# A change to a kernel

A Trainium2 kernel in raw Bass. Each change is traced through the code before it is run; then its result is given, and at the end why.

## The inputs

From the reference program:

~~~python
kernel_name = 'mk_recurrent_d1_jaxref_r4_9406a7'
_drawn_inputs = setup_inputs
def setup_inputs(seed: int=0):
    np.random.seed(seed)
    _w = jnp.asarray
    def _L0_attn_setup():
        import jax, jax.numpy as jnp
        import numpy as np
        import math
        EMBED_DIM = 256
        NUM_HEADS = 16
        HEAD_DIM = EMBED_DIM // NUM_HEADS
        key = jax.random.key(seed)
        ks = jax.random.split(key, 5)
        B, S, D = (2, 512, EMBED_DIM)
        s = 1.0 / math.sqrt(D)
        x = jax.random.normal(ks[0], (B, S, D), dtype=jnp.float32)
        W_qkv = jax.random.normal(ks[1], (3 * D, D), dtype=jnp.float32) * s
        b_qkv = jax.random.normal(ks[2], (3 * D,), dtype=jnp.float32) * 0.01
        W_out = jax.random.normal(ks[3], (D, D), dtype=jnp.float32) * s
        b_out = jax.random.normal(ks[4], (D,), dtype=jnp.float32) * 0.01
        return {'x': x, 'W_qkv': W_qkv, 'b_qkv': b_qkv, 'W_out': W_out, 'b_out': b_out}
    _L0_attn_in = _L0_attn_setup()
    def _L0_ffn_setup():
        import jax, jax.numpy as jnp
        import numpy as np
        B, S, H = (2, 1024, 256)
        I = 128
        E = 8
        TOPK = 2
        NGROUP = 2
        TOPK_GROUP = 1
        ROUTED_SCALE = 1.0
        def _silu(x):
            return x * jax.nn.sigmoid(x)
        key = jax.random.key(seed)
        ks = jax.random.split(key, 9)
        def w(k, shape, s=0.05):
            return jax.random.normal(k, shape, dtype=jnp.float32) * s
        return {'hidden_states': jax.random.normal(ks[0], (B, S, H), dtype=jnp.float32), 'router_weight': w(ks[1], (E, H)), 'correction_bias': w(ks[2], (E,)), 'w_gate': w(ks[3], (E, H, I)), 'w_up': w(ks[4], (E, H, I)), 'w_down': w(ks[5], (E, I, H)), 'sw_gate': w(ks[6], (H, I)), 'sw_up': w(ks[7], (H, I)), 'sw_down': w(ks[8], (I, H))}
    _L0_ffn_in = _L0_ffn_setup()
    _d = {'L0_attn_x': _L0_attn_in['x'], 'L0_attn_W_qkv': _L0_attn_in['W_qkv'], 'L0_attn_b_qkv': _L0_attn_in['b_qkv'], 'L0_attn_W_out': _L0_attn_in['W_out'], 'L0_attn_b_out': _L0_attn_in['b_out'], 'L0_ffn_router_weight': _L0_ffn_in['router_weight'], 'L0_ffn_correction_bias': _L0_ffn_in['correction_bias'], 'L0_ffn_w_gate': _L0_ffn_in['w_gate'], 'L0_ffn_w_up': _L0_ffn_in['w_up'], 'L0_ffn_w_down': _L0_ffn_in['w_down'], 'L0_ffn_sw_gate': _L0_ffn_in['sw_gate'], 'L0_ffn_sw_up': _L0_ffn_in['sw_up'], 'L0_ffn_sw_down': _L0_ffn_in['sw_down']}
    _x0 = _d['L0_attn_x']
    _d['L0_attn_x'] = jax.random.normal(jax.random.fold_in(jax.random.key(seed), 1), (4, 2048, 256), dtype=_x0.dtype)
    del _x0
    return _d
def setup_inputs(seed=0):
    import zlib
    import numpy as np
    out = dict(_drawn_inputs(seed))
    spreads = {}
    factors = {'L0_attn_b_qkv': 35.608,
     'L0_attn_b_out': 44.359,
     'L0_ffn_correction_bias': 14.972,
     'L0_ffn_router_weight': 3.602}
    for name, (base, spread) in spreads.items():
        noise = np.random.default_rng([zlib.crc32(name.encode()), seed]).standard_normal(out[name].shape)
        drawn = base * np.exp(spread * noise) if base else spread * noise
        out[name] = jnp.asarray(drawn.astype(out[name].dtype))
    for name, factor in factors.items():
        out[name] = (out[name] * factor).astype(out[name].dtype)
    return out
~~~

## The kernel

This version passes the check below. Parts that the changes do not touch are left out, as marked.

~~~python
import collections
import itertools
from contextlib import ExitStack
import numpy as np
import concourse.bass as bass
from concourse import mybir
ALU = mybir.AluOpType
ACT = mybir.ActivationFunctionType
AX = mybir.AxisListType
RMAX = bass.bass_isa.ReduceOp.max
F32 = mybir.dt.float32
BF16 = mybir.dt.bfloat16
F16 = mybir.dt.float16
U16 = mybir.dt.uint16
I32 = mybir.dt.int32
P = 128
B, S, D = 4, 2048, 256
H, HD = 16, 16
E, I = 8, 128
NE = E + 1
BH = B * H
DC = D // P
TB = 512
NBLK = B * S // TB
BPB = S // TB
TT = TB // P
# ... lines 27 to 38 left out
TILE_IN = 256
TILES_IN = 2 * B * S // TILE_IN + E
SLOTS_IN = TILES_IN * TILE_IN
# ... lines 42 to 44 left out
GROUP = 4
# ... lines 46 to 52 left out
BIAS = 1 + 3 * HD
STEEP = 3
XS = 2.0 ** 11
VW = 32
# ... lines 57 to 65 left out
HALF = 64
REACH = (192, 256, 256, 320, 448, 576, 768, 1088)
UNDER = 48.0
SUMS = HD + 1
def bf16_parts(a):
    parts, rest = [], np.asarray(a, np.float32)
    for _ in range(3):
        part = (rest.view(np.uint32) & np.uint32(0xFFFF0000)).view(np.float32)
        parts.append(part)
        rest = (rest - part).astype(np.float32)
    return parts
def f16_parts(a):
    parts, rest = [], np.asarray(a, np.float32)
    for _ in range(3):
        part = rest.astype(np.float16)
        parts.append(part.astype(np.float32))
# ... lines 82 to 91 left out
    whole = lambda c: not diag - P < c < diag
# ... lines 93 to 112 left out
    chunks, steps, at = [], [], {}
# ... lines 114 to 149 left out
def constants():
    slope = np.power(np.float32(2), np.float32(8) * -np.arange(H, dtype=np.float32) / np.float32(H)).astype(np.float32)
    pos = np.arange(S, dtype=np.float32)
    hi, lo = np.floor(pos / P) * P, pos % P
    ones = np.ones(S, np.float32)
    q_rows = np.zeros((H, RS, S), np.float32)
    k_rows = np.zeros((H, R0, S), np.float32)
# ... lines 157 to 161 left out
    j, k = np.arange(TB, dtype=np.float32), np.arange(P, dtype=np.float32)
    side = np.ones((ROWS, 1), np.float32)
    side[:RB] = -1.0
    head_of = np.zeros((P, DC, H), np.float32)
    for c in range(DC):
        head_of[np.arange(P), c, 8 * c + np.arange(P) // HD] = 1.0
    low = (np.arange(E)[None, :] < np.arange(E)[:, None]).astype(np.float32)
    q_const = np.zeros((H, RS + 2, S), np.float16)
    k_const = np.zeros((H, RS + 2, S), np.float16)
    for h in range(H):
        for n, part in enumerate(f16_parts(slope[h:h + 1] * np.float32(SLOPE_AT))):
            q_const[h, 4 * n:4 * n + 4] = [part * ones, part * ones, hi * POS_AT, lo * POS_AT]
            k_const[h, 4 * n:4 * n + 4] = [hi * POS_AT, lo * POS_AT, -part * ones, -part * ones]
    past = np.arange(P)[None].astype(np.float64) - np.arange(P)[:, None]
    decay = np.zeros((P, H, P), np.float32)
    for h in range(H):
        decay[:, h, :] = np.exp(-np.float64(slope[h]) * (np.abs(past) if h < STEEP else 2 * np.maximum(past, 0)))
    turn = np.ones((P, 1), np.float32)
    turn[BIAS:BIAS + RB] = turn[HALF + BIAS:HALF + BIAS + RB] = -1.0
    head_sum = np.zeros((P, DC, VW), np.float32)
    head_sum[:, :, 0:H] = head_of
    limit = np.full((H, KT, KT), 2.0 ** 42, np.float32)
    tiles_off = np.abs(np.arange(KT)[:, None] - np.arange(KT)[None])
# ... lines 185 to 188 left out
    return {
        "q_rows": as_bf16(q_rows).reshape(H * RS, S),
        "k_rows": as_bf16(k_rows).reshape(H * R0, S),
        "fold": (-2 * np.maximum(j[None] - k[:, None], 0)).astype(np.float32),
        "slopes": np.tile(slope[None], (P, 1)),
        "side": side,
        "head_of": head_of,
        "chosen": (np.arange(P) % VW == HD).astype(np.float32).reshape(P, 1),
        "lower": np.tile(low.reshape(1, E, E), (P, 1, 1)),
        "ident": np.eye(P, dtype=np.float32),
        "q_const": q_const,
        "k_const": k_const,
        "k_shift": np.full((H, S), SHIFT_AT_K, np.float16),
        "turn": turn,
        "spread": as_bf16(np.tile(np.ascontiguousarray(np.transpose(head_of, (2, 1, 0))).reshape(1, H, DC * P), (3, 1, 1))).reshape(3 * H, DC * P),
        "head_sum": as_bf16(head_sum),
        "decay": decay,
# ... lines 206 to 212 stand in the diff
        "limit": (limit * np.float32(SCORE)).astype(np.float32),
    }
class Room:
    def __init__(self, nc, ctx, tag, keep):
        self.nc, self.ctx, self.tag, self.held = nc, ctx, tag, keep["held"]
    def sb(self, name, shape, dt=F32):
        return self.ctx.enter_context(self.nc.sbuf_tensor(f"{name}_{self.tag}", shape, dt))
    def ps(self, name, shape, dt=F32):
        return self.ctx.enter_context(self.nc.psum_tensor(f"{name}_{self.tag}", shape, dt))
    def sem(self, name):
        handle = self.nc.alloc_semaphore(name=f"{name}_{self.tag}")
        self.held.append(handle)
        return handle
class Steps:
    def __init__(self, engine, sem, per):
        self.engine, self.sem, self.per = engine, sem, per
    def begin(self, turn):
# ... lines 230 to 236 left out
def tokens_stage(nc, a, keep):
    gate_all = keep["gate_all"]
    with ExitStack() as ctx:
# ... lines 240 to 283 left out
        stat, logits = keep["stat"], keep["logits"]
# ... lines 285 to 356 left out
        block_rows = lambda rows, j: rows[j * TB:(j + 1) * TB, :].rearrange("(t p) d -> p t d", p=P)
        with nc.Block() as block:
            @block.sync
            def _(sp):
                def load_x(j):
                    sp.dma_start(x_raw[:, j % 3], block_rows(x_rows, j)).then_inc(x_in[j % 3], 16)
                def store_parts(j, ks):
                    b, g = divmod(j, BPB)
                    cols = slice(g * TB, (g + 1) * TB)
                    for k in ks:
                        m = ORDER[k]
                        first = b * H + 8 * (m % DC)
                        dst = (q_stack if m < DC else k_stack)[first:first + 8, :, cols]
                        sp.wait_ge(part1, 4 * j + k + 1)
                        sp.wait_ge(part2, 4 * j + k + 1)
                        for n, part in enumerate((0, 0, 1) if m < DC else (0, 1, 0)):
                            sp.dma_start(dst[:, n * HD + 1:(n + 1) * HD + 1, :], parts[:, k, part, :]).then_inc(parts_out[k], 16)
# ... lines 374 to 391 left out
                def load_ahead(j):
                    if j == AHEAD:
# ... lines 394 to 397 left out
                        sp.wait_ge(const_in, 16 * 3 * B)
                        load_head(sp, keep, 0)
                    elif j == AHEAD + 1:
                        for dst, src in ((keep["turn"], a["turn"]), (keep["decay"], a["decay"])):
                            sp.dma_start(dst[:], src).then_inc(keep["consts_in"], 16)
# ... lines 403 to 407 left out
                with nc.allow_non_contiguous_dma(reason="512 biases, once"):
                    for group, sem in ((first_loads, raw_in), (loads, loaded)):
                        for dst, src in group:
                            sp.dma_start(dst, src).then_inc(sem, 16)
                load_x(1)
                load_x(2)
                for dst, src in expert_loads:
                    sp.dma_start(dst, src).then_inc(raw_e_in, 16)
                for b in range(B):
# ... lines 417 to 441 left out
                sp.wait_ge(const_in, 16 * 3 * B)
# ... lines 443 to 545 left out
            def _(act):
                def high(n, dst, src):
                    nc.scalar.activation(dst, src, ACT.Copy, scale=scale[:, n:n + 1]).then_inc(w_high, 1)
                def size(dst, src):
                    nc.scalar.activation(dst, src, ACT.Abs).then_inc(sized, 1)
# ... lines 551 to 556 left out
                def high_experts(k):
                    c, n = PIECES[k]
                    act.wait_ge(scaled, 2)
                    high(3, w_gu[:, 0, c, n, 0:E, :], raw_gu[:, c, n, 0:E, :])
# ... lines 561 to 574 left out
                def take_logits(j):
                    act.wait_ge(logit_mm, j + 1)
                    nc.scalar.activation(logits[:, j * TT:(j + 1) * TT, :].rearrange("p t e -> p (t e)"), GU[:, 3, 0:TT * E],
# ... lines 578 to 616 left out
                high(0, w_qkv[:, 0], raw_qkv)
                high(1, w_r[:, 0], raw_r)
                take_xT(0)
                high(2, w_gu[:, 0, :, :, E, :], raw_gu[:, :, :, E, :])
# ... lines 621 to 648 left out
                nc.scalar.activation(logits[:].rearrange("p t e -> p (t e)"), logits[:].rearrange("p t e -> p (t e)"), ACT.Sigmoid)
                nc.scalar.activation(spare[:], one[:], ACT.Exp)
            @block.vector
            def _(dve):
# ... lines 653 to 659 left out
                def scales(lo, hi, n):
# ... lines 661 to 663 left out
                    once(v.tensor_scalar(top.bitcast(I32), top.bitcast(I32), mask, None, ALU.bitwise_and))
# ... lines 665 to 783 left out
def store_head(engine, keep, n, sems):
    par, width = n % 2, block_of(n % H)
    weighted = keep["weighted"].rearrange("(n r) s -> n r s", r=HD)
    dst = weighted[n].rearrange("r (j g c) -> r g j c", g=BPB, c=width)
    line = keep["sums"][n + H:n + H + 1, :].rearrange("o (j g c) -> o g j c", g=BPB, c=width)
    for g in range(BPB):
        rows = keep["out"][par][VW * g:VW * g + SUMS, :]
        engine.dma_start(dst[:, g], rows[0:HD].rearrange("r (j c) -> r j c", c=width)).then_inc(sems[par], 16)
        engine.dma_start(line[:, g], rows[HD:SUMS].rearrange("r (j c) -> r j c", c=width)).then_inc(sems[par], 16)
def store_inverse(engine, keep, b, sem):
    for n in range(3):
        dst = keep["turned"][(3 * b + n) * H:(3 * b + n + 1) * H, :].rearrange("h (e c) -> (h e) c", c=D)
        engine.dma_start(dst, keep["recip_parts"][:, n, :]).then_inc(sem, 16)
def load_block(engine, a, keep, j, o, x, block_in):
# ... lines 798 to 803 left out
    rows = a["x"].rearrange("b s d -> (b s) d")[j * TB:(j + 1) * TB, :]
    engine.dma_start(x, rows.rearrange("(t p) d -> p t d", p=P)).then_inc(block_in, 16)
def invert(dve, v, keep, b):
    recip, sums, parts, least, most = keep["recip"], keep["sums_in"], keep["recip_parts"], keep["least"], keep["most"]
    at = Steps(dve, keep["inverted"], 6)
# ... lines 809 to 820 left out
def load_head(engine, keep, n):
    par = n % 2
    for dst, stack in ((keep["K"][par], keep["k_stack"]), (keep["Q"][par], keep["q_stack"])):
        rows = stack[n * HALF:(n + 1) * HALF, :]
        for half in range(2):
            engine.dma_start(dst[HALF * half:HALF * (half + 1), :], rows).then_inc(keep["stacks_in"][par], 16)
# ... lines 827 to 832 left out
def attend_stage(nc, a, keep):
# ... lines 834 to 841 left out
    ENDS = [*itertools.accumulate(c.width for c in CHUNKS * B)]
# ... lines 843 to 847 left out
    for g in range(NS * B):
# ... lines 849 to 855 left out
    FF_GAPS = iter((NC * b + st.chunks[0], s % 2) for b in range(B) for s, st in enumerate(STEPS) if len(st.chunks) > 1
                   and FF_FROM * BATCH <= 100 * ENDS[NC * b + st.chunks[0]])
    ff_gap = lambda side: next(c for c, par in FF_GAPS if par == side)
    FF_AT = [{part: ff_gap(side) for part, side in FF_SIDES.items()} for i in range(TILES_IN)]
    FF_TILES = {part: {FF_AT[i][where] + later: i for i in range(TILES_IN)} for part, (where, later) in FF_PARTS.items()}
# ... lines 861 to 867 left out
    NT = NBLK * TT
    GROUPS = 2 * NT // GROUP
    last_of = lambda c: STEPS[CHUNKS[c].step].chunks[-1]
    ROUTE_AT = [c for c in range(ROUTE_FROM, NC) if (c % 3 == 0 if CHUNKS[c].head < 4 else CHUNKS[c].head > 6 or c == last_of(c))]
    GAPS = [st.chunks[0] for st in STEPS if len(st.chunks) > 1]
    LIST_AT = [next(c for c in GAPS if c >= LIST_FROM + GROUP * (g + 1) + 2) for g in range(GROUPS)]
    assert len(set(LIST_AT)) == GROUPS
    with ExitStack() as ctx:
        r = Room(nc, ctx, "att", keep)
        Q, V_raw, decay, turn, ident = (keep[n] for n in ("Q", "V_raw", "decay", "turn", "ident"))
        K = [[keep["K"][n], r.sb(f"K{n}_turned", [P, S], F16)] for n in range(2)]
        V = [r.sb(f"V{n}", [P, KT, VW]) for n in range(2)]
        probs = [r.sb(f"probs{n}", [P, S]) for n in range(ROOMS)]
        out = keep["out"]
        sums, recip, recip_parts = keep["sums_in"], keep["recip"], keep["recip_parts"]
        least, most = keep["least"], keep["most"]
        limit = keep["o"][0:H, 3, 1, 0:KT * KT].rearrange("p (i k) -> p i k", k=KT)
        pair = keep["o"][0:H, 3, 1, KT * KT:KT * KT + 3 * B * KT].rearrange("p (n b t) -> p n b t", n=3, b=B)
        room, product, square = (keep["o"][0:H, n].rearrange("p c n -> p (c n)").rearrange("p (b i k) -> p b i k", b=B, k=KT) for n in range(3))
        within = keep["within"]
# ... lines 888 to 900 stand in the diff
        in_tile, listed_rows = (early[:, 2 * GROUP * 208 + n * 2 * TILES_IN:2 * GROUP * 208 + (n + 1) * 2 * TILES_IN] for n in range(2))
        w = early[:, 0:3 * WROW].rearrange("p (n k) -> p n k", k=WROW)
        xs = early[:, 3 * WROW:3 * WROW + 4 * D].rearrange("p (n t d) -> p n t d", t=2, d=D)
        free = 3 * WROW + 4 * D
        xT = early[:, free:free + DC * TILE_IN].bitcast(F16).rearrange("p (s c n) -> p s c n", s=2, c=DC)
        hid = early[:, free + DC * TILE_IN:free + (DC + 1) * TILE_IN]
        ys = r.sb("ys", [P, 2, 2, D])
        F = r.ps("F", [P, TB])
        lower = r.sb("lower", [P, E, E])
        b_c = r.sb("b_c", [P, E])
        starts = r.sb("starts", [P, TILES_IN])
        lane = r.sb("lane", [P, 1])
        later = r.sb("later", [P, P], BF16)
        every = r.sb("every", [P, P], BF16)
        scratch = [keep["o"][:, u, c].rearrange("p (t e) -> p t e", e=E) for u in range(BPB) for c in range(DC)]
        rank, comb, slot, pick, same, *run = scratch[:7]
        score = keep["logits"][:]
        choice = xs.rearrange("p n t d -> p (n t d)")[:, 0:NT * E].rearrange("p (t e) -> p t e", e=E)
        duo = ys[:].rearrange("p n t d -> p (n t d)")[:, 0:NT * 12].rearrange("p (t k) -> p t k", k=6)
        beside = ys[:].rearrange("p n t d -> p (n t d)")[:, NT * 12:NT * 16]
        group = beside[:, 0:NT * 2]
        gmask = beside[:, NT * 2:NT * 4].rearrange("p (t k) -> p t k", k=2)
        beat = early[:, 0:3 * WROW].bitcast(BF16)[:, 0:NT * E * E].rearrange("p (t e f) -> p t e f", e=E, f=E)
        behind = early[:, free + TILES_IN * E:free + TILES_IN * E + 3 * NT]
        wsum = behind[:, 0:NT]
        spot = behind[:, NT:3 * NT].rearrange("p (n t) -> p n t", n=2)
        th = r.sb("th", [P, TILE_IN])
        chosen = th[:].bitcast(BF16).rearrange("p (t e) -> p t e", e=E)
        size = r.sb("size", [P, E])
        size_int = r.sb("size_int", [P, E], I32)
# ... lines 931 to 933 left out
        past = early[:, 3 * WROW + 4 * D:3 * WROW + 4 * D + TILES_IN * E].rearrange("p (i e) -> p i e", e=E)
        expert = r.sb("expert", [P, TILES_IN])
# ... lines 936 to 951 left out
        spotted, listed, order_step, order_ready = r.sem("spotted"), r.sem("listed"), r.sem("order_step"), r.sem("order_ready")
# ... lines 953 to 957 left out
        ys_out = [r.sem(f"ys_out{n}") for n in range(2)]
        mix_in = [r.sem(f"mix_in{n}") for n in range(4)]
# ... lines 960 to 963 left out
        per_token = lambda t: t.unsqueeze(1).broadcast_to([P, NT, E])
        per_choice = lambda t: t.unsqueeze(2).broadcast_to([P, NT, E])
        route_loads = [(limit, a["limit"]), (lower[:], a["lower"]), (starts[:], a["starts"]), (lane[:], a["lane"]), (lanes[:], a["lanes"]),
                       (places[:], a["places"]), (tile_of[:], a["tile_of"]),
# ... lines 968 to 973 left out
        pairs = fetched
        PRODUCTS = [(c, wp, xp) for c in range(DC) for wp, xp in ((0, 0), (0, 1), (1, 0))]
        w_of = lambda i, part, c, n: w[:, i % 3, 0:WGU].bitcast(F16)[:, ((part * DC + c) * 2 + n) * I:((part * DC + c) * 2 + n + 1) * I]
        with nc.Block() as block:
            @block.sync
            def _(sp):
# ... lines 980 to 988 left out
                for dst, src in route_loads:
                    sp.dma_start(dst, src).then_inc(route_loaded, 16)
# ... lines 991 to 1008 left out
                sp.wait_ge(recip_out, 48 * (B - 1))
                for n in range(2):
                    sp.dma_start(keep["inverse"][0:3 * H, n, :], keep["turned"][3 * H * n:3 * H * (n + 1), :]).then_inc(keep["inverse_in"][n], 16)
                sp.dma_start(keep["spread"][:].bitcast(U16).rearrange("k c p -> k (c p)"), a["spread"]).then_inc(keep["w_o_in"], 16)
                sp.dma_start(keep["w_o"][:], a["wT_out"].rearrange("(c p) n -> p c n", p=P)).then_inc(keep["w_o_in"], 16)
                sp.wait_ge(mixed, NT)
                for u in range(BPB):
                    load_block(sp, a, keep, u, keep["o"][:, u], keep["x"][:, u], keep["block_in"][u])
                sp.wait_ge(o_out[0], 128 * (BH // 2))
                sp.wait_ge(o_out[1], 128 * (BH // 2 - 1))
            @block.gpsimd
            def _(pool):
                index = lambda ap: bass.IndirectOffsetOnAxis(ap=ap, axis=0)
                def load_tile(i):
                    if i > 2:
                        pool.wait_ge(ff_down, i - 2)
                    nc.gpsimd.indirect_dma_start(w[:, i % 3, :], None, keep["w_rows"], index(keep["owner"][:, i:i + 1])).then_inc(w_in[i % 3], 16)
                    if i > 1:
                        pool.wait_ge(ff_turned, i - 1)
                    for t in range(2):
# ... lines 1029 to 1043 stand in the diff
                load_tile(1)
                for i in range(TILES_IN):
                    if i + 2 < TILES_IN:
# ... lines 1047 to 1053 stand in the diff
            def _(pe):
                def scores(b, c):
                    chunk = CHUNKS[c]
                    h, par = chunk.head, chunk.head % 2
                    if c == FIRST_CHUNK[h]:
                        pe.wait_ge(stacks_in[par], 64 * (b * (H // 2) + h // 2 + 1))
                        pe.wait_ge(k_turned, b * H + h + 1)
                    if b > 0 or c >= SLOTS:
                        pe.wait_ge(expd, NC * b + c + 1 - SLOTS)
                    todo = [[(off + x0 - q0, k, x0, x1, side) for x0, x1, side in pieces(h, q0, q1, k)] for _, off, k, q0, q1 in chunk.runs]
                    for turn in itertools.zip_longest(*todo):
                        for bank, piece in enumerate(turn):
                            if piece is None:
                                continue
                            off, k, x0, x1, side = piece
                            rows = slice(HALF * bank, HALF * bank + (BIAS if side is None else HALF))
                            at = bank * TB + off
                            mm = pe.matmul(SC[:, (NC * b + c) % SLOTS, at:at + x1 - x0], K[par][side or 0][rows, k * P:(k + 1) * P],
                                           Q[par][rows, x0:x1], start=True, stop=True)
# ... lines 1073 to 1105 left out
                def list_group(g):
                    pe.wait_ge(spotted, g + 1)
                    for k in range(GROUP):
                        mark = marks[:, g % 2, k]
                        mm = pe.matmul(F[:, 0:4 * TILES_IN], mark[:, 0:P], mark[:, P:P + 4 * TILES_IN], start=(g == 0 and k == 0),
                                       stop=(g == GROUPS - 1 and k == GROUP - 1), skip_group_check=True)
                    mm.then_inc(listed, 1)
                def turn_tile(i):
# ... lines 1114 to 1116 left out
                    for c in range(DC):
                        for t in range(2):
                            at = c * TILE_IN + t * P
                            mm = pe.transpose(F[:, at:at + P], xs[:, i % 2, t, c * P:(c + 1) * P], ident[:])
                    mm.then_inc(ff_turned, 1)
                def gate_up(i, n):
# ... lines 1123 to 1127 left out
                    for k, (c, wp, xp) in enumerate(PRODUCTS):
                        mm = pe.matmul(F[:, n * TILE_IN:(n + 1) * TILE_IN], w_of(i, wp, c, n), xT[:, xp, c, :], start=(k == 0), stop=(k == len(PRODUCTS) - 1))
# ... lines 1130 to 1138 left out
                for b in range(B):
                    for s in range(NS):
                        for c in STEPS[s].chunks:
                            if c + SLOTS < NC:
                                scores(b, c + SLOTS)
                            elif b < B - 1:
# ... lines 1145 to 1147 left out
                            if b == 0 and c in LIST_AT:
                                list_group(LIST_AT.index(c))
# ... lines 1150 to 1163 left out
            def _(act):
                def gate_tanh(i):
# ... lines 1166 to 1168 left out
                    nc.scalar.activation(th[:], F[:, 0:TILE_IN], ACT.Tanh, scale=halve[:, 0:1]).then_inc(ff_tanh, 1)
                for b in range(B):
# ... lines 1171 to 1182 left out
            def _(dve):
# ... lines 1184 to 1211 left out
                        dve.wait_ge(recip_out, 48 * b)
                    else:
                        dve.wait_ge(extreme, 1)
                    yield from invert(dve, v, keep, b)
                def take_tile(i):
                    dve.wait_ge(ff_turned, i + 1)
                    if i > 0:
                        dve.wait_ge(ff_gu, 2 * i)
                    flat = xT[:, 0].rearrange("p c n -> p (c n)")
                    v.tensor_scalar(flat, F[:], XS, None, ALU.mult).then_inc(xT_high, 1)
                    dve.wait_ge(xT_high, i + 1)
                    v.scalar_tensor_tensor(out=xT[:, 1].rearrange("p c n -> p (c n)"), in0=F[:], scalar=XS, in1=flat,
                                           op0=ALU.mult, op1=ALU.subtract).then_inc(xT_ready, 1)
                def take_order():
                    dve.wait_ge(listed, GROUPS)
                    v.tensor_copy(in_tile, F[:, 0:2 * TILES_IN]).then_inc(order_step, 1)
                    dve.wait_ge(order_step, 1)
# ... lines 1229 to 1235 stand in the diff
                    if i > 0:
                        dve.wait_ge(ff_down, i)
                    v.scalar_tensor_tensor(out=hid[:], in0=th[:], scalar=1.0, in1=F[:, 0:TILE_IN],
                                           op0=ALU.add, op1=ALU.mult).then_inc(ff_half, 1)
                    dve.wait_ge(ff_half, i + 1)
                    v.scalar_tensor_tensor(out=hid[:], in0=F[:, TILE_IN:2 * TILE_IN], scalar=halve[:, 1:2], in1=hid[:],
                                           op0=ALU.mult, op1=ALU.mult).then_inc(ff_hid, 1)
# ... lines 1243 to 1252 stand in the diff
                            dve.wait_ge(half_mixed, t + 1)
                        v.scalar_tensor_tensor(out=acc, in0=pairs[:, t % 4, n, :], scalar=keep["share"][:, n, t:t + 1], in1=acc,
                                               op0=ALU.mult, op1=ALU.add).then_inc(sem, 1)
                def guard():
                    wide = [H, B, KT, KT]
                    of_query = lambda n: pair[:, n].unsqueeze(3).broadcast_to(wide)
                    of_key = lambda n: pair[:, n].unsqueeze(2).broadcast_to(wide)
                    dve.wait_ge(peaks_in, 48)
                    steps(v.tensor_tensor(room, limit.unsqueeze(1).broadcast_to(wide), of_query(2), ALU.subtract))
                    yield
                    steps(v.tensor_tensor(product, of_query(0), of_key(1), ALU.mult))
                    yield
                    steps(v.tensor_scalar(product, product, 1.05, None, ALU.mult))
                    yield
                    steps(v.tensor_tensor(square, room, room, ALU.mult))
                    yield
# ... lines 1269 to 1276 left out
                def route():
# ... lines 1278 to 1293 left out
                    at(v.tensor_tensor(gmask[:, :, 1:2], g2[:, :, 0:1], g2[:, :, 1:2], ALU.is_lt))
                    yield
                    for g in range(2):
                        ins = v.tensor_tensor(choice[:, :, 4 * g:4 * g + 4], choice[:, :, 4 * g:4 * g + 4],
                                              gmask[:, :, g:g + 1].broadcast_to([P, NT, 4]), ALU.mult)
                    at(ins)
                    yield
                    for e in range(E - 1):
                        mine, rest = choice[:, :, e:e + 1].broadcast_to([P, NT, E - 1 - e]), choice[:, :, e + 1:E]
                        v.tensor_tensor(beat[:, :, e + 1:E, e], mine, rest, ALU.is_ge)
                        yield
                        at(v.tensor_tensor(beat[:, :, e, e + 1:E], mine, rest, ALU.is_lt))
                        yield
                    for q in range(8):
                        some = slice(q * NT // 8, (q + 1) * NT // 8)
                        at(v.tensor_reduce(rank[:, some, :], beat[:, some], AX.X, ALU.add))
                        yield
                    v.tensor_scalar(chosen[:], rank, 1.5, None, ALU.is_lt).then_inc(marked, 1)
                    at(v.scalar_tensor_tensor(out=comb, in0=rank, scalar=1.5, in1=score, op0=ALU.is_lt, op1=ALU.mult))
# ... lines 1313 to 1326 left out
                    while d < NT:
                        v.tensor_copy(run[1 - par][:, 0:d, :], run[par][:, 0:d, :])
                        at(v.tensor_tensor(run[1 - par][:, d:NT, :], run[par][:, d:NT, :], run[par][:, 0:NT - d, :], ALU.add))
                        yield
                        par, d = 1 - par, 2 * d
                    at(v.tensor_scalar(size[:], run[par][:, NT - 1, :], TILE_IN - 1.0, None, ALU.add))
                    at(v.tensor_copy(size_int[:], size[:]))
                    at(v.tensor_scalar(size_int[:], size_int[:], -TILE_IN, None, ALU.bitwise_and))
                    at(v.tensor_copy(size[:], size_int[:]))
                    yield
                    at(v.tensor_tensor(ahead[:], lower[:], size[:].unsqueeze(1).broadcast_to([P, E, E]), ALU.mult))
                    at(v.tensor_reduce(base[:], ahead[:], AX.X, ALU.add))
                    at(v.tensor_tensor(end[:], base[:], size[:], ALU.add))
                    yield
                    dve.wait_ge(prefixed, 2)
                    at(v.tensor_tensor(slot, run[par], prefix, ALU.add))
                    yield
                    at(v.tensor_tensor(slot, slot, per_token(base[:]), ALU.add))
                    yield
                    at(v.tensor_scalar(pick, rank, 1.5, 2.0 ** 20, ALU.is_ge, ALU.mult))
                    yield
                    at(v.tensor_tensor(pick, pick, slot, ALU.add))
                    yield
                    at(v.tensor_reduce(spot[:, 0, :], pick, AX.X, ALU.min))
                    yield
                    at(v.scalar_tensor_tensor(out=pick, in0=rank, scalar=1.5, in1=slot, op0=ALU.is_lt, op1=ALU.mult))
                    yield
# ... lines 1354 to 1361 stand in the diff
                    yield
                    at(v.tensor_tensor(past, starts[:].unsqueeze(2).broadcast_to([P, TILES_IN, E]),
                                       end[:].unsqueeze(1).broadcast_to([P, TILES_IN, E]), ALU.is_ge))
                    yield
                    at(v.tensor_reduce(expert[:], past, AX.X, ALU.add))
                    yield
                    at(v.tensor_scalar(expert[:], expert[:], E - 1.0, float(P), ALU.min, ALU.mult))
                    at(v.tensor_scalar(expert[:], expert[:], lane[:], None, ALU.add))
                    v.tensor_copy(keep["owner"][:], expert[:]).then_inc(routed, 1)
                    yield
                    for n in range(2):
                        at(v.tensor_tensor(same, slot, per_choice(spot[:, n, :]), ALU.is_equal))
                        yield
                        at(v.tensor_tensor(same, same, comb, ALU.mult))
                        yield
                        at(v.tensor_reduce(keep["share"][:, n, :], same, AX.X, ALU.add))
                        yield
                    at.end()
                def listing():
                    for g in range(GROUPS):
                        if g > 1:
                            dve.wait_ge(listed, g - 1)
                        for k in range(GROUP):
                            t, n = divmod(GROUP * g + k, 2)
                            mark = marks[:, g % 2, k]
# ... lines 1387 to 1393 stand in the diff
                dve.wait_ge(consts_in, 32)
                turn_k(0)
                for n in range(2):
                    ins = v.memset(V[n][:], 1.0)
                ins.then_inc(v_ones, 1)
                dve.wait_ge(v_ones, 1)
                for n in range(2):
                    stage_v(n)
                routing, guarding, marking = route(), guard(), listing()
                inverting = [reciprocals(b) for b in range(B - 1)]
                v.memset(least[:], 1.0)
                v.memset(most[:], 1.0).then_inc(extreme, 1)
                undo = keep["undo"][:, 3:4]
                v.tensor_scalar(halve[:, 0:1], undo, 0.5, None, ALU.mult)
                v.scalar_tensor_tensor(out=halve[:, 1:2], in0=undo, scalar=0.5, in1=undo, op0=ALU.mult, op1=ALU.mult)
                for n in range(BH):
                    b, h = divmod(n, H)
# ... lines 1411 to 1439 left out
def deliver_stage(nc, a, keep, out_dram):
# ... lines 1441 to 1444 left out
    with ExitStack() as ctx:
# ... lines 1446 to 1474 left out
        block_rows = lambda rows, j: rows[j * TB:(j + 1) * TB, :].rearrange("(t p) d -> p t d", p=P)
        with nc.Block() as block:
            @block.sync
            def _(sp):
                def load_inverse(b):
                    rows = keep["turned"][3 * b * H:3 * (b + 1) * H, :]
                    sp.dma_start(inverse[0:3 * H, b % 2, :], rows).then_inc(inverse_in[b % 2], 16)
# ... lines 1482 to 1490 left out
                sp.dma_start(sums[:], keep["sums"][B * H:(B + 1) * H, :].rearrange("h (e c) -> (h e) c", c=D)).then_inc(sums_in, 16)
                for j in range(AHEAD, NBLK):
                    sp.wait_ge(done, j - AHEAD + 1)
                    load(j)
                    if j == AHEAD + 2:
                        sp.wait_ge(spread_mm, BPB)
                        load_inverse(2)
                        sp.wait_ge(inverted, 6 * B)
                        store_inverse(sp, keep, B - 1, inverse_out)
# ... lines 1500 to 1575 left out
            def _(dve):
# ... lines 1577 to 1604 left out
                for j in range(NBLK):
# ... lines 1606 to 1608 left out
                    if j == 2:
                        dve.wait_ge(sums_in, 16)
                        for _ in invert(dve, v, keep, B - 1):
# ... lines 1612 to 1614 left out
                v.tensor_scalar(keep["redo"][0:1, :], G[0:1, D:D + 1], P + H - 0.5, None, ALU.is_lt)
def general_tokens_stage(nc, a, keep):
    x_all, gate_all = keep["x_all"], keep["gate_all"]
    with ExitStack() as ctx:
# ... lines 1619 to 1724 left out
        for c in range(DC):
            rows = slice(c * P, (c + 1) * P)
            for n, (w, sw) in enumerate((("w_gate", "sw_gate"), ("w_up", "sw_up"))):
                gu_loads += [(raw_gu[:, c, n, 0:E, :], a[w][:, rows, :].rearrange("e p i -> p e i")),
                             (raw_gu[:, c, n, E, :], a[sw][rows, :])]
# ... lines 1730 to 1744 left out
        with nc.Block() as block:
            @block.sync
            def _(sp):
                def load_x(j):
                    sp.dma_start(x_all[:, bass.ds(j * TT, TT), :], x_rows[bass.ds(j * TB, TB), :].rearrange("(t p) d -> p t d", p=P)).then_inc(x_in, 16)
                def store_parts(b, g):
                    j = b * BPB + g
                    for k, m in enumerate(ORDER):
                        dst = (q_parts if m < DC else k_parts)[bass.ds(b * H + 8 * (m % DC), 8), :, :, g * TB:(g + 1) * TB]
# ... lines 1754 to 1756 left out
                        for n in range(3):
                            sp.dma_start(dst[:, n], parts[:, k % 2, n, :]).then_inc(parts_out[k % 2], 16)
# ... lines 1759 to 1766 left out
                with nc.allow_non_contiguous_dma(reason="512 biases, once"):
                    for group, sem in ((first_loads, raw_in), (gu_loads[:4], raw_gu_in[0]), (gu_loads[4:], raw_gu_in[1]), (loads, loaded)):
                        for dst, src in group:
                            sp.dma_start(dst, src).then_inc(sem, 16)
                with sp.Fori(0, B - 1) as b:
# ... lines 1772 to 1775 left out
                for g in range(BPB):
                    if g < BPB - 1:
                        sp.wait_ge(turned, (B - 1) * BPB + g + 1)
                        load_x((B - 1) * BPB + g + 1)
                    store_parts(B - 1, g)
# ... lines 1781 to 1897 left out
            def _(act):
                def high(n, dst, src):
                    nc.scalar.activation(dst, src, ACT.Copy, scale=scale[:, n:n + 1]).then_inc(w_high, 1)
                def size(dst, src):
                    nc.scalar.activation(dst, src, ACT.Abs).then_inc(sized, 1)
# ... lines 1903 to 1952 left out
                high(0, w_qkv[:, 0], raw_qkv)
                high(1, w_r[:, 0], raw_r)
                take_xT(0, 0)
                act.wait_ge(scaled, 2)
                for c in range(DC):
                    high(2, w_gu[:, 0, c].rearrange("p w e i -> p (w e i)"), flat_gu(c))
# ... lines 1959 to 1964 left out
            def _(dve):
# ... lines 1966 to 1973 left out
                def scales(lo, hi, n):
# ... lines 1975 to 1977 left out
                    once(v.tensor_scalar(top.bitcast(I32), top.bitcast(I32), mask, None, ALU.bitwise_and))
# ... lines 1979 to 1986 left out
                def tile_of(j, t):
                    return x_all[:, bass.ds(j * TT + t, 1), :].rearrange("p o d -> p (o d)")
                def ln_stats(j):
                    ln.begin(j)
                    dve.wait_ge(x_in, 16 * (j + 1))
                    for t in range(TT):
                        last = v.bn_stats(stats[:, t, :], tile_of(j, t))
# ... lines 1994 to 1999 left out
                def ln_apply(j):
                    dve.wait_ge(std_ready, j + 1)
                    ln(v.reciprocal(rstd[:], std[:]))
                    for t in range(TT):
                        ins = v.tensor_scalar(x[:, t, :], tile_of(j, t), mv[:, t, 0:1], rstd[:, t:t + 1], ALU.subtract, ALU.mult)
                    ins.then_inc(xn_ready, 1)
                    ln.end()
                def rivals(j):
# ... lines 2008 to 2016 left out
                    step(v.tensor_tensor(gmask[:, :, 1:2], g2[:, :, 0:1], g2[:, :, 1:2], ALU.is_lt))
# ... lines 2018 to 2024 left out
                    step(v.tensor_tensor(tie[:], other, me, ALU.is_equal))
                def weights(j):
# ... lines 2027 to 2029 left out
                    step(v.scalar_tensor_tensor(out=comb[:], in0=rank[:], scalar=1.5, in1=score[:], op0=ALU.is_lt, op1=ALU.mult))
# ... lines 2031 to 2119 left out
                for c in range(DC):
                    dve.wait_ge(w_high, 2 + c + 1)
                    low = w_gu[:, 1, c].rearrange("p w e i -> p (w e i)")
                    high = w_gu[:, 0, c].rearrange("p w e i -> p (w e i)")
                    v.scalar_tensor_tensor(out=low, in0=flat_gu(c), scalar=scale[:, 2:3], in1=high,
# ... lines 2125 to 2137 left out
def general_load_stacks(engine, a, keep, n, Q, K, sem, shifted=True):
# ... lines 2139 to 2144 left out
    at = R0
    for part in range(3):
        rows = (3 - part) * HD
        engine.dma_start(Q[at:at + rows, :], q[bass.ds(first, rows), :]).then_inc(sem, 16)
        same = k[bass.ds(first + part * HD, HD), :].unsqueeze(0).broadcast_to([3 - part, HD, S])
        engine.dma_start(K[at:at + rows, :], same).then_inc(sem, 16)
        at += rows
LOADS = 16 * 9
def general_attention_stage(nc, a, keep, tag):
    SLOT, BACK = ring_slots()
    with ExitStack() as ctx:
# ... lines 2156 to 2191 left out
        with nc.Block() as block:
            @block.sync
            def _(sp):
# ... lines 2195 to 2205 left out
                for dst, src in ((side[:], a["side"]), (fold[:], a["fold"]), (slopes[:], a["slopes"]), (chosen[:], a["chosen"])):
                    sp.dma_start(dst, src).then_inc(loaded, 16)
# ... lines 2208 to 2302 left out
            def _(dve):
# ... lines 2304 to 2330 left out
                def body(i, last, first=False):
                    for par in range(2):
                        n, more = 2 * i + par, par == 0 or not last
                        for kt in range(2, KT):
                            fold_bias(n, par, kt)
                            if not (first and par == 0):
                                if kt in QUARTER_AT:
                                    reciprocals(n - 1, 1 - par, QUARTER_AT.index(kt))
# ... lines 2339 to 2372 left out
                steps(v.tensor_scalar(keep["redo"][0:1, :], SC[0:1, 0, 0, 0:1], BPB - 0.5, None, ALU.is_lt))
                steps.end()
def general_maximum_stage(nc, a, keep):
    with ExitStack() as ctx:
# ... lines 2377 to 2393 left out
        with nc.Block() as block:
# ... lines 2395 to 2398 left out
            def _(act):
                for dst, src in ((fold[:], a["fold"]), (slopes[:], a["slopes"]), (side[:], a["side"]), (ident[:], a["ident"])):
                    act.dma_start(dst, src).then_inc(loaded, 16)
# ... lines 2402 to 2455 left out
def general_output_stage(nc, a, keep, out_dram):
    x_all, gate_all = keep["x_all"], keep["gate_all"]
    with ExitStack() as ctx:
# ... lines 2459 to 2472 left out
        with nc.Block() as block:
            @block.sync
            def _(sp):
                sp.dma_start(w_o[:], a["wT_out"].rearrange("(c p) n -> p c n", p=P)).then_inc(loaded, 16)
                with sp.Fori(0, B) as b:
# ... lines 2478 to 2484 left out
            def _(act):
                with act.Fori(0, B) as b:
# ... lines 2487 to 2490 left out
                for u in range(BPB):
                    act.wait_ge(stored[u], 16 * (B + 1))
            @block.tensor
            def _(pe):
                pe.wait_ge(loaded, 16)
                with pe.Fori(0, B) as b:
# ... lines 2497 to 2506 left out
            def _(dve):
# ... lines 2508 to 2515 left out
                                          gate_all[:, bass.ds(j * TT, TT), :], ALU.mult))
                    v.tensor_tensor(yy, yy, x_all[:, bass.ds(j * TT, TT), :], ALU.add).then_inc(done, 1)
                dve.sem_inc(done, BPB)
                for u in range(BPB):
                    dve.sem_inc(stored[u], 16)
                with dve.Fori(0, B) as b:
                    steps.begin(b)
                    for g in range(BPB):
                        finish(b, g)
                    steps.end()
def build(nc, a, out):
    with ExitStack() as ctx:
        scratch = lambda name, shape, dt: nc.dram_tensor(name, shape, dt).ap()
        hold = lambda name, shape, dt=F32: ctx.enter_context(nc.sbuf_tensor(name, shape, dt))
        keep = {
            "held": [],
# ... lines 2532 to 2538 stand in the diff
            "sums": scratch("sums", ((B + 1) * H, S), F32),
            "turned": scratch("turned", (B * 3 * H, S), BF16),
            "weighted": scratch("weighted", (BH * HD, S), F32),
            "stats": scratch("stats", (3 * VW, NBLK * TT), F32),
            "q_parts": scratch("q_parts", (BH * 3 * HD, S), BF16),
            "k_parts": scratch("k_parts", (BH * 3 * HD, S), BF16),
            "values": scratch("values", (BH * P, KT * HD), F32),
            "shifts": scratch("shifts", (BH * RC, S), BF16),
            "heads": scratch("heads", (BH * P, TB), F32),
            "recips": scratch("recips", (BH * BPB, TB), F32),
        }
        with ExitStack() as fast:
            pass_on = lambda name, shape, dt=F32: fast.enter_context(nc.sbuf_tensor(name, shape, dt))
            keep |= {
                "stat": pass_on("stat", [P, NBLK, TT]),
                "undo": pass_on("undo", [P, 4]),
                "logits": pass_on("logits", [P, NBLK * TT, E]),
                "share": pass_on("share", [P, 2, NBLK * TT]),
                "place": pass_on("place", [P, 2, NBLK * TT], I32),
# ... lines 2558 to 2563 left out
                "owner": pass_on("owner", [P, TILES_IN], I32),
# ... lines 2565 to 2607 left out
def kernel(**inputs):
# ... lines 2609 to 2614 left out
    a = {k: nc.dram_tensor(f"in_{k}", v.shape, mybir.dt.from_np(v.dtype), kind="ExternalInput").ap()
         for k, v in arrays.items()}
    out = nc.dram_tensor("out", (B, S, D), F32, kind="ExternalOutput").ap()
# ... lines 2618 to 2620 left out
~~~

## The check

Each version is built for the chip and then run in the instruction-level simulator with its race detector on. The run must end, and the outputs must be finite and agree with the reference within bounds. A version can fail by a data race, a semaphore race, a deadlock, NaN or inf, wrong values, a read of memory that it has not written, or a refusal by the build. The simulator fills memory that was never written with NaN and refuses most reads of bytes that still belong to an earlier tile.

## Change 1, to the kernel above

~~~diff
--- before.py
+++ after.py
@@ -206,7 +206,7 @@
         "starts": np.tile(np.arange(TILES_IN, dtype=np.float32)[None] * TILE_IN, (P, 1)),
         "lanes": np.tile(np.arange(P, dtype=np.float16)[None], (P, 1)),
         "places": np.tile(np.arange(2 * TILES_IN, dtype=np.float16)[None], (P, 1)),
-        "tile_of": np.tile(np.arange(NBLK * TT, dtype=np.float32)[None], (P, 1)),
+        "tile_of": np.tile(np.arange(2 * TILES_IN, 2 * (TILES_IN + NBLK * TT), dtype=np.float32)[None], (P, 1)),
         "lane": np.arange(P, dtype=np.float32).reshape(P, 1),
         "later": as_bf16(np.triu(np.ones((P, P), np.float32), 1) - 1),
         "every": as_bf16(np.ones((P, P), np.float32)),
@@ -888,17 +888,18 @@
         SC = r.ps("SC", [P, SLOTS, 2 * TB])
         O = r.ps("O", [P, TB])
         row_of = r.sb("row_of", [P, 2, TILES_IN], I32)
+        home_of = keep["logits"][:].rearrange("p t e -> p (t e)")[:, 0:2 * TILES_IN].bitcast(I32).rearrange("p (t i) -> p t i", t=2)
         halve = r.sb("halve", [P, 2])
         early = keep["x"][:].rearrange("p u t d -> p (u t d)")
         fetched = early[:, 0:8 * D].rearrange("p (n k d) -> p n k d", k=2, d=D)
         lanes = r.sb("lanes", [P, P], F16)
         places = r.sb("places", [P, 2 * TILES_IN], F16)
-        tile_of = r.sb("tile_of", [P, NT])
-        high_int = r.sb("high_int", [P, 2, NT], I32)
+        tile_of = r.sb("tile_of", [P, 2 * NT])
         high = r.sb("high", [P, 2, NT])
         low = r.sb("low", [P, 2, NT])
         marks = early[:, 0:2 * GROUP * 208].bitcast(F16).rearrange("p (g k n) -> p g k n", g=2, k=GROUP)
         in_tile, listed_rows = (early[:, 2 * GROUP * 208 + n * 2 * TILES_IN:2 * GROUP * 208 + (n + 1) * 2 * TILES_IN] for n in range(2))
+        no_row = early[:, 2 * GROUP * 208 + 4 * TILES_IN:2 * GROUP * 208 + 6 * TILES_IN]
         w = early[:, 0:3 * WROW].rearrange("p (n k) -> p n k", k=WROW)
         xs = early[:, 3 * WROW:3 * WROW + 4 * D].rearrange("p (n t d) -> p n t d", t=2, d=D)
         free = 3 * WROW + 4 * D
@@ -1029,15 +1030,14 @@
                         nc.gpsimd.indirect_dma_start(xs[:, i % 2, t, :], None, keep["xn"], index(row_of[:, t, i:i + 1])).then_inc(xs_in[i % 2], 16)
                 def store_tile(i):
                     pool.wait_ge(ff_y, i + 1)
-                    dst = keep["ys"][i * TILE_IN:(i + 1) * TILE_IN, :].rearrange("(t p) d -> p t d", p=P)
-                    pool.dma_start(dst, ys[:, i % 2]).then_inc(ys_out[i % 2], 16)
+                    for t in range(2):
+                        nc.gpsimd.indirect_dma_start(keep["ys"], index(home_of[:, t, i:i + 1]), ys[:, i % 2, t, :], None).then_inc(ys_out[i % 2], 16)
                 def fetch(t):
                     pool.wait_ge(expd, fetch_at(t))
                     if t > 3:
                         pool.wait_ge(mixed, t - 3)
-                    for n in range(2):
-                        nc.gpsimd.indirect_dma_start(pairs[:, t % 4, n, :], None, keep["ys"],
-                                                     index(keep["place"][:, n, t:t + 1])).then_inc(mix_in[t % 4], 16)
+                    rows = keep["ys"][2 * TILES_IN * P:, :].rearrange("(n t p) d -> p t n d", n=2, p=P)
+                    pool.dma_start(pairs[:, t % 4], rows[:, t]).then_inc(mix_in[t % 4], 16)
                 pool.wait_ge(routed, 1)
                 pool.wait_ge(order_ready, 1)
                 load_tile(0)
@@ -1047,7 +1047,7 @@
                         load_tile(i + 2)
                     store_tile(i)
                 for n in range(2):
-                    pool.wait_ge(ys_out[n], 16 * (TILES_IN // 2))
+                    pool.wait_ge(ys_out[n], 32 * (TILES_IN // 2))
                 for t in range(NBLK * TT):
                     fetch(t)
             @block.tensor
@@ -1229,7 +1229,16 @@
                     v.scalar_tensor_tensor(out=listed_rows, in0=F[:, 2 * TILES_IN:4 * TILES_IN], scalar=float(P), in1=in_tile,
                                            op0=ALU.mult, op1=ALU.add).then_inc(order_step, 1)
                     dve.wait_ge(order_step, 2)
-                    v.tensor_copy(row_of[:].rearrange("p t i -> p i t"), listed_rows.rearrange("p (i t) -> p i t", t=2)).then_inc(order_ready, 1)
+                    v.tensor_scalar(no_row, places[:], float(P), lane[:], ALU.mult, ALU.add).then_inc(order_step, 1)
+                    dve.wait_ge(order_step, 3)
+                    v.scalar_tensor_tensor(out=no_row, in0=listed_rows, scalar=float(P), in1=no_row, op0=ALU.is_lt, op1=ALU.mult)
+                    v.tensor_scalar(in_tile, listed_rows, -float(2 * TILES_IN * P), None, ALU.add).then_inc(order_step, 1)
+                    dve.wait_ge(order_step, 4)
+                    v.tensor_copy(row_of[:].rearrange("p t i -> p i t"), in_tile.rearrange("p (i t) -> p i t", t=2))
+                    v.tensor_tensor(listed_rows, listed_rows, no_row, ALU.add).then_inc(order_step, 1)
+                    dve.wait_ge(order_step, 5)
+                    v.tensor_copy(home_of.rearrange("p t i -> p i t"), listed_rows.rearrange("p (i t) -> p i t", t=2))
+                    v.tensor_scalar(row_of[:], row_of[:], B * S - 1, None, ALU.bitwise_and).then_inc(order_ready, 1)
                 def gated(i):
                     dve.wait_ge(ff_tanh, i + 1)
                     dve.wait_ge(ff_gu, 2 * i + 2)
@@ -1243,10 +1252,10 @@
                 def take_y(i):
                     dve.wait_ge(ff_down, i + 1)
                     if i > 1:
-                        dve.wait_ge(ys_out[i % 2], 16 * (i // 2))
+                        dve.wait_ge(ys_out[i % 2], 32 * (i // 2))
                     v.tensor_copy(ys[:, i % 2].rearrange("p t d -> p (t d)"), F[:]).then_inc(ff_y, 1)
                 def mix(t):
-                    dve.wait_ge(mix_in[t % 4], 32 * (t // 4 + 1))
+                    dve.wait_ge(mix_in[t % 4], 16 * (t // 4 + 1))
                     acc = gate_all[:, t, :]
                     for n, sem in enumerate((half_mixed, mixed)):
                         if n:
@@ -1354,8 +1363,8 @@
                     at(v.tensor_reduce(spot[:, 1, :], pick, AX.X, ALU.max))
                     yield
                     at(v.tensor_copy(keep["place"][:], spot[:]))
-                    at(v.tensor_scalar(high_int[:], keep["place"][:], -P, None, ALU.bitwise_and))
-                    at(v.tensor_copy(high[:], high_int[:]))
+                    at(v.tensor_scalar(keep["place"][:], keep["place"][:], -P, None, ALU.bitwise_and))
+                    at(v.tensor_copy(high[:], keep["place"][:]))
                     yield
                     at(v.tensor_tensor(low[:], spot[:], high[:], ALU.subtract))
                     at(v.tensor_scalar(high[:], high[:], 1.0 / P, None, ALU.mult))
@@ -1387,7 +1396,7 @@
                             v.tensor_scalar(mark[:, 0:P], lanes[:], low[:, n, t:t + 1], None, ALU.is_equal)
                             v.tensor_scalar(mark[:, P:P + 2 * TILES_IN], places[:], high[:, n, t:t + 1], lane[:], ALU.is_equal, ALU.mult)
                             ins = v.tensor_scalar(mark[:, P + 2 * TILES_IN:P + 4 * TILES_IN], places[:], high[:, n, t:t + 1],
-                                                  tile_of[:, t:t + 1], ALU.is_equal, ALU.mult)
+                                                  tile_of[:, NT * n + t:NT * n + t + 1], ALU.is_equal, ALU.mult)
                             if k == GROUP - 1:
                                 ins.then_inc(spotted, 1)
                             yield
@@ -2532,7 +2541,7 @@
             "gate_all": hold("gate_all", [P, NBLK * TT, D]),
             "redo": hold("redo", [1, 1], I32),
             "xn": scratch("xn", (B * S, D), F32),
-            "ys": scratch("ys", (SLOTS_IN, D), F32),
+            "ys": scratch("ys", (2 * (TILES_IN * P + B * S), D), F32),
             "w_rows": scratch("w_rows", (E * P, WROW), F32),
             "q_stack": scratch("q_stack", (BH * HALF, S), F16),
             "k_stack": scratch("k_stack", (BH * HALF, S), F16),
~~~

### Trace

1. The hunks in order:
   - `tile_of` constant: values become 144 to 271 (TILES_IN = 2·8192/256 + 8 = 72, NBLK·TT = 64), so 128 columns.
   - Attend allocations: `home_of` is a view of `keep["logits"]`, `tile_of` gets 2·NT columns, `high_int` goes, and `no_row` is a view of `early`.
   - `store_tile` becomes two scatters through `home_of`. `fetch` becomes one plain DMA.
   - The final `ys_out` wait is 32 per tile.
   - `take_order` gains steps on `order_step` 3 to 5, then `order_ready`.
   - `take_y` waits 32·(i//2), and `mix` waits 16 per turn.
   - `keep["place"]` is masked in place, and the mark indexes `tile_of` by n and t.
   - The DRAM scratch `ys` has 2·(72·128 + 8192) = 34816 rows.

2. Constant and marks. NT = 64, so `tile_of[:, NT * n + t:...]` reads column 0 for t=0, n=0, column 64 for t=0, n=1, and column 127 for t=63, n=1. Their values are 144, 208 and 271. The load moves [128,128] into [128,128]. The mark is float16, as `marks` is a F16 bitcast, and 271 is exact there. A mark has 128 + 288 = 416 halves, the 208 words reserved, so nothing there has widened.

3. What the matmul lists. Each slot receives one token at most, so F gives lane p in the first 144 columns and 144 + 64n + t in the next 144. `listed_rows` is then 128·(144 + 64n + t) + p = 18432 + 8192n + 128t + p, at most 34815, and is 0 for an empty slot. These are exact in fp32.

4. Does an empty slot get a safe, distinct home? `no_row` starts as places·128 + lane, between 0 and 18431, different for every slot. The next line multiplies it by `listed_rows` < 128, which is true only for the zeros. The sum is 128·place + p for an empty slot and the listed value for a real one. Real homes start at 18432, so the sets cannot meet and every index is unique. The Trainium skill's page on DMA and descriptors demands unique indices within one scatter, and that holds, across scatters too.

5. Source rows. `in_tile` becomes listed − 18432. A real slot gives 8192n + token, and `bitwise_and` with 8191 leaves the token. An empty slot gives −18432, whose low 13 bits are 6144, a valid row of `xn` (8192 rows). The mask acts on I32 `row_of` with an immediate, the same kind of operation as `size_int` with `-TILE_IN`.

6. Same-engine order in `take_order`. The Trainium skill's page on the Vector engine warns that a read right after a write needs a semaphore.
   - `no_row` is written (inc 3), and wait 3 precedes its in-place product.
   - That product has no increment, but the `in_tile` subtraction behind it does (inc 4). The queue is strict FIFO, so wait 4 covers both before `row_of` reads `in_tile` and the addition reads `no_row`.
   - The addition increments to 5 behind the `row_of` copy. Wait 5 covers `home_of` reading `listed_rows` and the mask reading `row_of`.
   - The last instruction raises `order_ready` to 1, with the `home_of` copy in front of it.

   Pool waits `order_ready` 1 before `load_tile(0)`, and every `store_tile` comes later in its program. No operand pair lacks its wait.

7. Which live bytes does `no_row` touch? It occupies words 1664 + 288 = 1952 to 2096 of `early`. Marks end at word 1664. `beat` covers words 0 to 2048, but its last reader is the `rank` reduction, before any mark exists. Weight loads into `w` follow `order_ready`. The definition of WROW is left out; no access to `early` by another engine precedes that semaphore except the listing's matmuls, and `dve.wait_ge(listed, GROUPS)` ends those.

8. Is `logits` free for `home_of`? It has 512 words per partition and the view takes 144, viewed as [P,2,72] int32. Its printed readers in this stage go through `score`, and the last is the `comb` product, ahead of `spot`, hence of every mark and of `listed`. Attend's hidden lines could mention it, but no printed line after that does. DVE writes both halves before Pool reads them.

9. `place` in place. `at(v.tensor_copy(keep["place"][:], spot[:]))`, then the mask, then `high` from the masked value: the same three counted steps as before, so the count of `Steps` does not move. `low` = `spot` − `high` still reads the unmasked `spot`. The one printed reader that needed unmasked `place` was the old gather in `fetch`, now gone.

10. Scatter and its semaphores. The argument order (out, out_offset, in, in_offset) agrees with the gathers, which put None second; here None is last. For tile 0, t=1 the 128 rows of `ys[:, 0, 1, :]` go to `home_of[:, 1, 0]`, made with the same (i t) split as `row_of`. Each tile adds 2·16 = 32.
    - `take_y(2)` waits 32, which only tile 0 can have supplied, because `store_tile(2)` waits `ff_y` 3.
    - `take_y(36)` waits 32·18, the even tiles 0 to 34.
    - `take_y(71)` waits 32·35, the odd tiles 1 to 69.
    - The final wait is 32·36 on each parity.

    No partial count can stand in for a full one.

11. Could scatters in flight together count as a write conflict on DRAM? Two of one tile, or of neighbouring tiles, are unordered and all write the same tensor. Their rows are disjoint by step 4. Judged by addresses, nothing overlaps. Whether the detector takes an indirect write by its actual rows is not shown by any printed line, so this remains the one open risk.

12. Fetch. `keep["ys"][18432:]` has 16384 rows, split as n=2, t=64, p=128. `rows[:, t]` is [128, 2, 256], row 8192n + 128t + p, matching step 3, and `pairs[:, t % 4]` has the same shape. Every such row was written, since each token has its two slots. Pool has waited both `ys_out` totals, so the data has landed and the `w` region under `pairs` is finished with. One DMA adds 16: `mix(0)` waits 16, `mix(5)` 32, `mix(63)` 256. Fetch t waits `mixed` t−3, so a slot's next load cannot start before its last use or mingle counts. `share[:, n, t]` meets choice n.

13. Space and builder. `tile_of` grows by 256 bytes per partition and `high_int` frees 512. Operands are all SBUF for DVE, DRAM and SBUF for Pool.

14. Weighing: indices, values, waits and lifetimes all close. The riskiest new access is the pair of unordered scatters into `ys`, closed by the line that adds `no_row` to `listed_rows`, which makes all homes distinct. The forecast is a pass, with a race report over the scatters as the less likely alternative.

Verdict before the run: it passes the check (chance of passing: 77 in 100).

### Result

The version passed the check.

## Why change 1 passed

A near version failed with a data race:

~~~text
RaceCondition: Single-core race (core 0)
WRITE(ys) without proper synchronization with prior op WRITE(ys) that updates ys_out0_att to 496, but this WRITE only waited on ys_out0_att >= 480. Both are SDMA packets (numbered per (queue, engine) ring, over the whole run, in the order their producers registered them): prior is packets on SWDGE queue 0 (qPoolDynamic) engines 3,4,5,6,7,8,9,10,11,12,13,14,15 (#159 on engine 0); current is packets on SWDGE queue 0 (qPoolDynamic) engines 0,1,2,3,4,5,6,7,8,9,10,11,12,13,14,15 (#160 on engine 0): the two DMAs spray these bytes over their engines differently (or the simulator does not know which e [cut]
[cut]
~~~

From that version to this one:

~~~diff
--- before.py
+++ after.py
@@ -207,5 +207,5 @@
         "lanes": np.tile(np.arange(P, dtype=np.float16)[None], (P, 1)),
         "places": np.tile(np.arange(2 * TILES_IN, dtype=np.float16)[None], (P, 1)),
-        "tile_of": np.tile(np.arange(1, 2 * NBLK * TT + 1, dtype=np.float32)[None], (P, 1)),
+        "tile_of": np.tile(np.arange(2 * TILES_IN, 2 * (TILES_IN + NBLK * TT), dtype=np.float32)[None], (P, 1)),
         "lane": np.arange(P, dtype=np.float32).reshape(P, 1),
         "later": as_bf16(np.triu(np.ones((P, P), np.float32), 1) - 1),
@@ -900,4 +900,5 @@
         marks = early[:, 0:2 * GROUP * 208].bitcast(F16).rearrange("p (g k n) -> p g k n", g=2, k=GROUP)
         in_tile, listed_rows = (early[:, 2 * GROUP * 208 + n * 2 * TILES_IN:2 * GROUP * 208 + (n + 1) * 2 * TILES_IN] for n in range(2))
+        no_row = early[:, 2 * GROUP * 208 + 4 * TILES_IN:2 * GROUP * 208 + 6 * TILES_IN]
         w = early[:, 0:3 * WROW].rearrange("p (n k) -> p n k", k=WROW)
         xs = early[:, 3 * WROW:3 * WROW + 4 * D].rearrange("p (n t d) -> p n t d", t=2, d=D)
@@ -1036,5 +1037,5 @@
                     if t > 3:
                         pool.wait_ge(mixed, t - 3)
-                    rows = keep["ys"][P:, :].rearrange("(n t p) d -> p t n d", n=2, p=P)
+                    rows = keep["ys"][2 * TILES_IN * P:, :].rearrange("(n t p) d -> p t n d", n=2, p=P)
                     pool.dma_start(pairs[:, t % 4], rows[:, t]).then_inc(mix_in[t % 4], 16)
                 pool.wait_ge(routed, 1)
@@ -1229,9 +1230,13 @@
                                            op0=ALU.mult, op1=ALU.add).then_inc(order_step, 1)
                     dve.wait_ge(order_step, 2)
-                    v.tensor_copy(home_of[:].rearrange("p t i -> p i t"), listed_rows.rearrange("p (i t) -> p i t", t=2))
-                    v.tensor_scalar(in_tile, listed_rows, -float(P), None, ALU.add).then_inc(order_step, 1)
+                    v.tensor_scalar(no_row, places[:], float(P), lane[:], ALU.mult, ALU.add).then_inc(order_step, 1)
                     dve.wait_ge(order_step, 3)
-                    v.tensor_copy(row_of[:].rearrange("p t i -> p i t"), in_tile.rearrange("p (i t) -> p i t", t=2)).then_inc(order_step, 1)
+                    v.scalar_tensor_tensor(out=no_row, in0=listed_rows, scalar=float(P), in1=no_row, op0=ALU.is_lt, op1=ALU.mult)
+                    v.tensor_scalar(in_tile, listed_rows, -float(2 * TILES_IN * P), None, ALU.add).then_inc(order_step, 1)
                     dve.wait_ge(order_step, 4)
+                    v.tensor_copy(row_of[:].rearrange("p t i -> p i t"), in_tile.rearrange("p (i t) -> p i t", t=2))
+                    v.tensor_tensor(listed_rows, listed_rows, no_row, ALU.add).then_inc(order_step, 1)
+                    dve.wait_ge(order_step, 5)
+                    v.tensor_copy(home_of.rearrange("p t i -> p i t"), listed_rows.rearrange("p (i t) -> p i t", t=2))
                     v.tensor_scalar(row_of[:], row_of[:], B * S - 1, None, ALU.bitwise_and).then_inc(order_ready, 1)
                 def gated(i):
@@ -2537,5 +2542,5 @@
             "redo": hold("redo", [1, 1], I32),
             "xn": scratch("xn", (B * S, D), F32),
-            "ys": scratch("ys", (2 * B * S + P, D), F32),
+            "ys": scratch("ys", (2 * (TILES_IN * P + B * S), D), F32),
             "w_rows": scratch("w_rows", (E * P, WROW), F32),
             "q_stack": scratch("q_stack", (BH * HALF, S), F16),
~~~

It could most easily have broken in the scatters of `store_tile`, which nothing orders between the two halves of a tile. The code has 72·256 = 18432 slots and 16384 token choices, so 2048 slots are empty, and every empty slot lists 0. `no_row` is set to 128·place + lane, kept only where `listed_rows` is below 128, and added by `v.tensor_tensor(listed_rows, listed_rows, no_row, ALU.add)`. Empty slots thus get distinct rows in 0 to 18431, and real ones start at 128·144 = 18432.

The near version copied `listed_rows` straight into `home_of`, with `tile_of` from 1 and a `ys` of `2 * B * S + P` rows. Every empty slot lists 0 there and nothing is added, so all 2048 empty slots were written to row 0. Its message names two writes of `ys`: the prior brings `ys_out0_att` to 496, the current had waited for 480. `take_y(30)` waits 32·15 = 480, so the prior is likely the first half of tile 30 and the current its second half.

The rule, from the message: two of Pool's DMA writes to the same bytes need a wait or an explicit drain between them. That row was never fetched (`keep["ys"][P:, :]`), so wrong output on a chip does not follow from it; not run.

The trace in hindsight. The forecast was right. Step 4 decided it: places up to 143 give `no_row` at most 143·128 + 127 = 18431, below the first real home 18432, so no two slots share a row. The recounts agree: 34816 rows, −18432 masked to 6144, words 1952 to 2096, waits of 32·18 and 32·35, and 256 for `mix(63)`. Step 11's doubt is settled for this run: the detector accepted the disjoint scatters, while it reported a write pair in the near version, whose homes collide. Steps 7 and 8 rest partly on left-out lines, as to who else uses `early` and `logits`; the pass reported no conflict there.

To carry over. When a plain store becomes indirect scatters with no wait between them, work out the index of the empty or padding slots as well as the real ones, and check that it is unique across all scatters in flight, even if those rows are never read.
